# A change to a kernel

A Trainium2 kernel in Tile. Each change is traced through the code before it is run; then its result is given, and at the end why.

## The inputs

From the reference program:

~~~python
kernel_name = 'mk_hybrid_d1_jaxref_r4_5c9068'
~~~

The reference program's inputs, by name, type and shape:

~~~text
L0_attn_a_x: float32 [4, 1024, 256]
L0_attn_a_ln_gamma: float32 [256]
L0_attn_a_ln_beta: float32 [256]
L0_attn_a_w_qkv: float32 [256, 768]
L0_attn_a_b_qkv: float32 [768]
L0_attn_a_w_out: float32 [256, 256]
L0_attn_a_b_out: float32 [256]
L0_attn_b_Wk: float32 [64, 256]
L0_attn_b_Wv: float32 [64, 256]
L0_attn_b_Wq: float32 [64, 256]
L0_attn_b_Wo: float32 [256, 64]
L0_attn_b_ckw: float32 [64, 4]
L0_attn_b_ckb: float32 [64]
L0_attn_b_cvw: float32 [64, 4]
L0_attn_b_cvb: float32 [64]
L0_attn_b_cqw: float32 [64, 4]
L0_attn_b_cqb: float32 [64]
L0_attn_b_mW1: float32 [64, 64]
L0_attn_b_mW2: float32 [64, 64]
L0_attn_b_aW: float32 [64, 256]
L0_attn_b_ab: float32 [64]
L0_attn_b_eW: float32 [64, 256]
L0_attn_b_eb: float32 [64]
L0_attn_b_tW: float32 [64, 256]
L0_attn_b_tb: float32 [64]
L0_attn_b_norm_g: float32 [256]
L0_attn_b_gW: float32 [256, 256]
L0_attn_b_gb: float32 [256]
L0_ffn_weight: float32 [256, 256]
~~~

## The kernel

This version passes the check below. Parts that the changes do not touch are left out, as marked.

~~~python
from collections import deque
from contextlib import ExitStack
import concourse.bass as bass
import concourse.tile as tile
from concourse import mybir
from concourse.masks import make_identity
from concourse._compat import with_exitstack
F32 = mybir.dt.float32
AF = mybir.ActivationFunctionType
ALU = mybir.AluOpType
AX = mybir.AxisListType
PSUM = bass.MemoryType.PSUM
DRAM = bass.MemoryType.DRAM
P = 128
B, S, C = 4, 1024, 256
NT = S // P
H, HD = 16, 16
SL = 32
NG = H // 4
KR = HD + 1
VW = 8 * KR + SL - KR
D = 64
N5 = 512
EPS_LN = 1e-5
OWN = {mybir.EngineType.PE, mybir.EngineType.DVE, mybir.EngineType.Activation}
BLOCKS = ((0, 256), (256, 256), (512, 256), (768, 256))
@with_exitstack
def tile_hybrid(ctx: ExitStack, tc: tile.TileContext, x, ln_gamma, ln_beta, w_qkv, b_qkv, w_out, b_out,
# ... lines 29 to 31 left out
    V, G, A = nc.vector, nc.gpsimd, nc.scalar
    T = nc.tensor
    keep = ctx.enter_context(tc.tile_pool(name="keep", bufs=1))
    small = ctx.enter_context(tc.tile_pool(name="small", bufs=4))
    drk = ctx.enter_context(tc.tile_pool(name="drk", bufs=1, space=DRAM))
    drp = ctx.enter_context(tc.tile_pool(name="drp", bufs=2, space=DRAM))
    ident = keep.tile([P, P], F32, name="ident")
# ... lines 39 to 41 left out
    X = keep.tile([P, B, NT, C], F32, name="X")
    ffn = keep.tile([P, 2, C], F32, name="ffn")
    wo = keep.tile([P, 2, C], F32, name="wo")
    dq = [drk.tile([C, S], F32, name=f"dq{b}") for b in range(B)]
    dk = [drk.tile([C, S], F32, name=f"dk{b}") for b in range(B)]
    dv = [drk.tile([2, P, NT, VW], F32, name=f"dv{b}") for b in range(B)]
    dh = [drk.tile([P, 2, B, P], F32, name=f"dh{c}") for c in range(NT)]
    dzer = drk.tile([NG, N5], F32, name="dzer")
    def rsqrt(src, n, scale, eps, name):
        t = small.tile([P, 8], F32, tag="rs_in", name=f"rsi_{name}")
        r = small.tile([P, 8], F32, tag="rs_out", name=f"rso_{name}")
        V.tensor_scalar(t[:, :n], src, float(scale), float(eps), ALU.mult, ALU.add)
        G.tensor_tensor(out=r[:, :n], in0=t[:, :n], in1=nhalf[:, :n], op=ALU.pow)
        return r
    def norm_stats(src, n, name):
        st = small.tile([P, 4, 6], F32, tag="ln_st", name=f"st_{name}")
        mv = small.tile([P, 4, 2], F32, tag="ln_mv", name=f"mv_{name}")
        for i in range(n):
            V.bn_stats(st[:, i, :], src[i])
            V.bn_aggr(mv[:, i, :], st[:, i, :])
        r = rsqrt(mv[:, :n, 1], n, 1.0, EPS_LN, name)
# ... lines 63 to 73 stand in the diff
        return t.rearrange("p b t -> p (b t)")
    cst = ctx.enter_context(tc.tile_pool(name="cst2", bufs=1))
    wvk = cst.tile([P, 2, P], F32, name="wvk")
    wqq = cst.tile([P, 2, P], F32, name="wqq")
    wae = cst.tile([P, 2, P], F32, name="wae")
    wt = cst.tile([P, 2, D], F32, name="wt")
    woT = cst.tile([D, C], F32, name="woT")
    gwT = cst.tile([P, 2, C], F32, name="gwT")
    gb_bc = cst.tile([P, C], F32, name="gb_bc")
    cw_vk = cst.tile([P, 5], F32, name="cw_vk")
    cw_qq = cst.tile([P, 5], F32, name="cw_qq")
    b_ae = cst.tile([P, 1], F32, name="b_ae")
    b_t = cst.tile([P, 1], F32, name="b_t")
    off = cst.tile([P, 2], F32, name="off")
    ident4 = cst.tile([P, 4, P], F32, name="ident4")
    oa = cst.tile([D, P], F32, name="oa")
    oe = cst.tile([P, P], F32, name="oe")
    ot = cst.tile([P, 2], F32, name="ot")
# ... lines 92 to 97 stand in the diff
    xsp = ctx.enter_context(tc.tile_pool(name="xsp", bufs=1))
    def new_state(c):
        s1 = stp.tile([P, B, 2, D], F32, tag="s1", name=f"s1_{c}")
        s2 = stp.tile([P, B, D], F32, tag="s2", name=f"s2_{c}")
        w2 = stp.tile([D, B, D], F32, tag="w2", name=f"w2_{c}")
        return s1, s2, w2
    state = new_state(0)
    slp = ctx.enter_context(tc.tile_pool(name="slp", bufs=1))
    vp = ctx.enter_context(tc.tile_pool(name="vp", bufs=2))
    ngp = ctx.enter_context(tc.tile_pool(name="ngp", bufs=2))
    ptp = ctx.enter_context(tc.tile_pool(name="ptp", bufs=4))
    epp = ctx.enter_context(tc.tile_pool(name="epp", bufs=1))
    pools = {"a": ctx.enter_context(tc.tile_pool(name="asp", bufs=3))}
    dnp = ctx.enter_context(tc.tile_pool(name="dnp", bufs=2))
    aTp = ctx.enter_context(tc.tile_pool(name="aTp", bufs=3))
    taken = [0]
    banks = ExitStack()
    def share(**of):
        banks.close()
        for name, bufs in of.items():
            pools[name] = banks.enter_context(tc.tile_pool(name=f"ps_{name}{taken[0]}", bufs=bufs, space=PSUM))
    def mps(shape, name, columns=256):
        taken[0] += columns
        return pools["m"].tile(shape, F32, tag="m", name=name)
    kslots = [slp.tile([P, S], F32, name=f"kslot{i}") for i in range(5)]
    qslots = [slp.tile([P, N5], F32, name=f"qslot{i}") for i in range(3)]
# ... lines 124 to 126 left out
    units = [
        (k, b, tuple(range(g, g + N5 // w)))
        for k, (t0, w) in enumerate(BLOCKS)
# ... lines 130 to 135 left out
    for u, (k, b, gs) in enumerate(units):
        for e in range(len(gs)):
            k_slot[u, e] = len(k_slot) % len(kslots)
    def load_keys(u, groups):
        if u >= U:
            return
        k, b, gs = units[u]
# ... lines 143 to 149 left out
    def load_queries(u):
        if u >= U or u in qS:
            return
        k, b, gs = units[u]
        t0, w = BLOCKS[k]
# ... lines 155 to 162 left out
    def load_values(u):
        k, b, gs = units[u]
# ... lines 165 to 168 left out
    def maxima(u, n, pr):
        k, b, gs = units[u]
        j, hf = n // 2, n % 2
# ... lines 172 to 174 left out
        ps = pools["x"].tile([P, 2, N5], F32, tag="x", name=f"mx_{u}_{n}_{pr}")
# ... lines 176 to 198 left out
    def scores(u, kc, pr):
        k, b, gs = units[u]
        w = BLOCKS[k][1]
        ps = [mps([P, N5], f"sc_{u}_{kc}_{pr}") for e in range(2)]
# ... lines 203 to 209 left out
        pt = pts[u, kc, pr] = ptp.tile([P, 2, N5], F32, tag="pt", name=f"pt_{u}_{kc}_{pr}")
# ... lines 211 to 213 left out
    def weigh(u, kc, parts):
        k, b, gs = units[u]
# ... lines 216 to 228 left out
        if kc == NT - 1 and parts[-1] == 1:
            got_av[u] = pools["a"].tile([P, N5], F32, tag="a", name=f"a_{u}")
            V.tensor_copy(got_av[u], avs[u])
    got_av, outT = {}, {}
    def settle(u):
        k, b, gs = units[u]
        a, w = got_av.pop(u), BLOCKS[k][1]
        cc = gs[0] // 2
        if cc == 0:
            outT[k, b] = aTp.tile([P, 2, w], F32, tag="aT", name=f"aT_{k}_{b}")
# ... lines 239 to 243 left out
        for e in range(2):
            nc.sync.dma_start(t[e * D : (e + 1) * D, :], da[:, 1:KR, e * w : (e + 1) * w])
        yield 4
        rd = small.tile([P, 16], F32, tag="rd", name=f"rd_{u}")
        V.reciprocal(rd, dn)
        dd = drp.tile([4, N5], F32, tag="dd", name=f"dd_{u}")
        nc.sync.dma_start(dd.rearrange("i (x n) -> (i x) n", n=16), rd)
        rb = dnp.tile([P, w], F32, tag="rb", name=f"rb_{u}")
        for e in range(2):
            nc.sync.dma_start(
                rb[e * D : (e + 1) * D, :], dd[:, e * w : (e + 1) * w].unsqueeze(1).to_broadcast([4, HD, w])
            )
        yield 4
        V.tensor_mul(t, t, rb)
# ... lines 258 to 292 stand in the diff
        hnT = turned(hn, "hnT")
        yield 1
        V.tensor_add(Xi, Xi, times(hnT, ffn, "pf"))
# ... lines 296 to 315 stand in the diff
    def piece(lane):
        w = lanes[lane][0]
        n = taken[0]
        gap = next(w[0], None)
        used = taken[0] - n
        at["now"] += used / 1500
        if gap is None:
            lanes[lane].pop(0)
        else:
            w[1] = at["now"] + gap
        return used
    def beside(pace):
        at["due"] = min(at["due"] + pace, 1500)
        done = 0
        for lane in lanes:
            while lanes[lane] and lanes[lane][0][1] <= at["now"] and at["due"] >= 1 and done < 700:
                used = piece(lane)
                at["due"] -= used
                done += used
        return done
    def alone():
        while any(lanes.values()):
            due = [(w[0][1], lane) for lane, w in lanes.items() if w]
            at["now"] = max(at["now"], min(due)[0])
            piece(next(lane for t, lane in due if t <= at["now"]))
# ... lines 341 to 393 stand in the diff
                G.memset(r[:, :, 0:3], 0.0)
            else:
                G.tensor_copy(r[:, :, 0:3], carry[what])
# ... lines 397 to 432 stand in the diff
        V.memset(eta[:, :, 0:1], 0.0)
        V.memset(oma[:, :, 0:1], 0.0)
        def scan(dst, factor, added, r=slice(0, P)):
            V.tensor_tensor_scan(
                out=flat(dst)[r, :], data0=flat(factor)[r, :], data1=flat(added)[r, :], initial=0.0,
                op0=ALU.mult, op1=ALU.add,
            )
        scan(x1, eta, fe, slice(0, D))
        yield 1
        au1 = own("au1")
        scan(au1, oma, x1)
# ... lines 444 to 454 stand in the diff
        scan(ms, oma, ls)
        ps = mps(full, f"kqp_{c}", 560)
        for b in range(B):
            T.matmul(ps[:, b, :], lhsT=vk[D:, b, :], rhs=qq[D:, b, :], start=True, stop=True)
# ... lines 459 to 509 stand in the diff
        V.scalar_tensor_tensor(
            out=dra[:, 1], in0=prn, scalar=0.5, in1=nat[:, :, :D], op0=ALU.mult, op1=ALU.subtract
        )
        yield 1
        da = mps([P, B, D], f"da_{c}", 480)
# ... lines 515 to 521 stand in the diff
        n2 = small.tile([P, B], F32, tag="n2", name=f"n2_{c}")
        V.tensor_mul(n2, ss[:, 0, :], kk)
        V.tensor_mul(ss[:, 1, :], ss[:, 1, :], ss[:, 2, :])
# ... lines 525 to 581 stand in the diff
            piece("outputs")
        rp = mps([D, B, P], f"rp_{c}", 1120)
        for b in range(B):
            T.matmul(rp[:, b, :], lhsT=s2[:, b, :], rhs=hau[:, b, :], start=True, stop=False)
            T.matmul(rp[:, b, :], lhsT=rw[:, b, :], rhs=ahm[:, b, :], start=False, stop=True)
# ... lines 587 to 609 stand in the diff
                for cc in range(2):
                    T.matmul(
                        ps[:, e, :], lhsT=hidT[:, cc, p.start + e, :], rhs=gwT[:, cc, :], start=cc == 0, stop=cc == 1
                    )
# ... lines 614 to 642 stand in the diff
            for e in range(2):
# ... lines 644 to 651 stand in the diff
                ps = mps([P, P], f"{name}{cc}")
                T.transpose(ps[:, :rows], src[:rows, cc * P : (cc + 1) * P], ident[:rows, :rows])
                V.tensor_copy(dst[:, cc, :], ps[:, :rows])
        with nc.allow_non_contiguous_dma(reason="small constants"):
            for t, w_, b_, r in (
                (cw_vk, cvw, cvb, slice(0, D)), (cw_vk, ckw, ckb, slice(D, P)),
                (cw_qq, cqw, cqb, slice(0, D)), (cw_qq, cqw, cqb, slice(D, P)),
            ):
                nc.sync.dma_start(t[r, 0:4], w_)
                nc.sync.dma_start(t[r, 4:5], b_.rearrange("(p o) -> p o", o=1))
            nc.sync.dma_start(b_ae[:D, :], ab.rearrange("(p o) -> p o", o=1))
            nc.sync.dma_start(b_ae[D:, :], eb.rearrange("(p o) -> p o", o=1))
            nc.sync.dma_start(b_t[:D, :], tb.rearrange("(p o) -> p o", o=1))
            nc.sync.dma_start(b_t[D:, :], tb.rearrange("(p o) -> p o", o=1))
            ng_bc = sp.tile([P, C], F32, name="ng_bc")
# ... lines 667 to 670 left out
        for n, (dst, lo, hi) in enumerate(((wvk, Wv, Wk), (wqq, Wq, Wq), (wae, aW, eW))):
            t = sp.tile([P, C], F32, tag="nat", name=f"nat{n}")
# ... lines 673 to 676 left out
        tn = sp.tile([D, C], F32, tag="nat", name="tn")
# ... lines 678 to 684 left out
        for oc in range(2):
# ... lines 686 to 688 left out
            V.tensor_copy(woT[:, o], ps[:D, :])
            for ic in range(2):
                ps = mps([P, P], f"gwps{oc}{ic}")
                T.transpose(ps, gn[:, oc, ic * P : (ic + 1) * P], ident)
                V.tensor_tensor(out=gwT[:, ic, o], in0=ps, in1=ng_bc[:, o], op=ALU.mult)
            yield 1
        for i in range(4):
            G.tensor_copy(ident4[:, i, :], ident)
        G.memset(oa, -0.05 / D)
        G.memset(oe, 0.45 / D)
        G.memset(ot, 0.0)
        G.memset(ot[:D, 0:1], 1.0 / D)
        G.memset(ot[D:, 1:2], 1.0 / D)
        G.memset(off[:, 0:1], 0.95)
# ... lines 703 to 709 stand in the diff
        V.tensor_copy(j2[:D, :D], ident[:D, :D])
        V.tensor_copy(j2[D:, :D], ident[D:, D:])
        yield 1
        m1 = sp.tile([D, P], F32, name="m1")
        m2 = sp.tile([D, P], F32, name="m2")
        G.memset(m1, 0.0)
        G.memset(m2, 0.0)
        nc.sync.dma_start(m1[:, D:], mW1)
        nc.sync.dma_start(m2[:, :D], mW2)
        s1, s2, w2 = state
        ps1 = mps([P, D], "m1ps")
        T.transpose(ps1, m1, ident[:D, :D])
# ... lines 722 to 731 left out
    with tc.manual_schedule(engines=OWN):
        share(m=8)
        with ExitStack() as s1_:
# ... lines 735 to 739 left out
            hTp = s1_.enter_context(tc.tile_pool(name="hTp", bufs=1))
# ... lines 741 to 761 left out
            with tc.tile_pool(name="set", bufs=1) as sp:
# ... lines 763 to 795 left out
                ones = sp.tile([P, P], F32, name="ones")
# ... lines 797 to 819 left out
            def project(b):
                hT = hTp.tile([P, 2, S], F32, tag="hT", name=f"hT_{b}")
                for hf in range(2):
# ... lines 823 to 827 left out
                    mv = small.tile([P, 4, 2], F32, tag="ln_mv", name=f"mv_a{b}{hf}")
# ... lines 829 to 859 left out
                for n in (0, 2, 1, 3):
                    dst = (dq if n < 2 else dk)[b][(n % 2) * P : (n % 2) * P + P, :]
# ... lines 862 to 874 left out
                for i in range(0, NT, 2):
                    ps = mps([P, 2, C], f"vps_{b}_{i}", 1024)
                    for e in range(2):
                        o = (i + e) * P
                        for cc in range(2):
                            T.matmul(
                                ps[:, e, :], lhsT=hT[:, cc, o : o + P], rhs=wg[:, cc, 2 * C :],
                                start=cc == 0, stop=cc == 1,
                            )
                    for e in range(2):
                        V.tensor_copy(
                            vh[:, :, i + e, :, 1:], ps[:, e, :].rearrange("p (g h d) -> p g h d", g=2, d=HD)
                        )
                    yield 1
                for g in range(2):
                    nc.sync.dma_start(dv[b][g], v[:, g])
# ... lines 891 to 904 stand in the diff
            def settling(u):
                through("settle", lambda key: key <= u - 2)
                through("finish", lambda key: key <= u - 5)
                start("settle", settle(u), u)
            todo = deque((u, n) for u in range(U) for n in range(NT))
            LIGHT, PACE = 500, 1200
            LEAD = 3
            def half(u, kc, pr):
# ... lines 913 to 925 left out
            late = None
            n0 = sum(1 for k, _, _ in units if k == 0)
            def unit(u):
                nonlocal late
                for kc in range(NT):
                    if kc == 0:
                        load_keys(u + 1, range(1, 4))
                    if kc == 3:
                        if u + 2 < n0:
                            through("before", lambda key: key <= units[u + 2][1])
# ... lines 936 to 939 left out
                    for pr in range(2):
                        half(u, kc, pr)
                        if pr == 0:
                            light = beside(PACE) < LIGHT
                        if late is not None and (light or pr == 1):
                            weigh(*late, (pr,) if light else (0, 1))
                            at["now"] += 0.2 if light else 0.4
                            if late[1] == NT - 1 and pr == 1:
# ... lines 948 to 965 stand in the diff
                for u in range(2):
                    load_queries(u)
                    load_keys(u, range(2 - u))
                load_values(0)
                for b in range(1, B):
                    start("before", project(b), b)
                    if b == 2:
                        start("before", memory_setup(sp2), b)
                for _ in range(NT + LEAD):
# ... lines 975 to 978 left out
                    unit(u)
                through("before")
        with ExitStack() as ph:
            pools["wk"] = ph.enter_context(tc.tile_pool(name="wk", bufs=3))
            pools["lp"] = ph.enter_context(tc.tile_pool(name="lp", bufs=1))
            pools["op"] = ph.enter_context(tc.tile_pool(name="op", bufs=1))
            pools["hid"] = ph.enter_context(tc.tile_pool(name="hidp", bufs=2))
            start("memory", memory())
# ... lines 987 to 994 stand in the diff
_B = ['Wk', 'Wv', 'Wq', 'Wo', 'ckw', 'ckb', 'cvw', 'cvb', 'cqw', 'cqb', 'mW1', 'mW2', 'aW', 'ab', 'eW', 'eb', 'tW', 'tb',
      'norm_g', 'gW', 'gb']
_INS = [f'L0_attn_a_{n}' for n in _A] + [f'L0_attn_b_{n}' for n in _B] + ['L0_ffn_weight']
_OUTS = [((B, S, C), 'float32')]
def kernel(**inputs):
    import numpy as _np
    import concourse.bacc as _bacc
    import concourse.tile as _tile
    from concourse import mybir as _mybir
    from concourse.bass_utils import run_bass_kernel_spmd as _run
    nc = _bacc.Bacc("TRN2", target_bir_lowering=False, num_devices=1)
    arrays, args = {}, []
    for name in _INS:
        a = _np.ascontiguousarray(inputs[name])
        arrays[f"in_{name}_dram"] = a
        args.append(nc.dram_tensor(f"in_{name}_dram", a.shape, _mybir.dt.from_np(a.dtype), kind="ExternalInput").ap())
    for i, (shape, dtype) in enumerate(_OUTS):
        dt = _mybir.dt.from_np(_np.dtype(dtype))
        args.append(nc.dram_tensor(f"out_{i}_dram", shape, dt, kind="ExternalOutput").ap())
# ... lines 1014 to 1016 left out
    got = tuple(r.results[0][f"out_{i}_dram"] for i in range(len(_OUTS)))
    return got[0]
~~~

## The check

Each version is built for the chip and then run in the instruction-level simulator with its race detector on. The run must end, and the outputs must be finite and agree with the reference within bounds. A version can fail by a data race, a semaphore race, a deadlock, NaN or inf, wrong values, a read of memory that it has not written, or a refusal by the build. The simulator fills memory that was never written with NaN and refuses most reads of bytes that still belong to an earlier tile. Tile gives a tile its slot at its first write; tiles of one tag take their slots in the order in which the code first writes them, while other ready work may be reordered; a deadlock over slots is found when the kernel is built.

## Change 1, to the kernel above

~~~diff
--- before.py
+++ after.py
@@ -63,11 +63,15 @@
         nb = small.tile([P, 4], F32, tag="ln_nb", name=f"nb_{name}")
         G.tensor_mul(nb[:, :n], mv[:, :n, 0], r[:, :n])
         G.tensor_scalar(nb[:, :n], nb[:, :n], -1.0, None, ALU.mult)
-        return r, nb
+        return mv, r, nb
     def norm_apply(dst, src, rn, n):
-        r, nb = rn
+        mv, r, nb = rn
         for i in range(n):
             A.activation(dst[i], src[i], AF.Identity, scale=r[:, i : i + 1], bias=nb[:, i : i + 1])
+    def norm_apply_here(dst, src, rn, n):
+        mv, r, nb = rn
+        for i in range(n):
+            V.tensor_scalar(dst[i], src[i], mv[:, i, 0:1], r[:, i : i + 1], ALU.subtract, ALU.mult)
     def row(src):
         return src.rearrange("(o c) -> o c", o=1).partition_broadcast(P)
     def flat(t):
@@ -92,6 +96,7 @@
     j1 = cst.tile([P, P], F32, name="j1")
     j2 = cst.tile([P, P], F32, name="j2")
     thn = cst.tile([P, NT, B], F32, name="thn")
+    els = [cst.tile([P, B], F32, name=f"el{i}") for i in range(2)]
     fe = cst.tile([P, B, P], F32, name="fe")
     x1 = cst.tile([P, B, P], F32, name="x1")
     stp = ctx.enter_context(tc.tile_pool(name="stp", bufs=2))
@@ -258,35 +263,63 @@
         yield 1
         if cc == 1:
             ended(u)
+    def settle_here(u):
+        k, b, gs = units[u]
+        a, w = got_av.pop(u), BLOCKS[k][1]
+        at = pools["wk"].tile([P, 2, H // 2, HD], F32, tag="w", name="at_last")
+        tp = mps([P, 2, H // 2, SL], "tp_last")
+        for e in range(2):
+            for g in range(2):
+                T.transpose(
+                    tp[:, e, 4 * g : 4 * g + 4, :].rearrange("p h s -> p (h s)"),
+                    a[:, g * w + e * P : g * w + (e + 1) * P], ident,
+                )
+        rd = small.tile([P, 2, H // 2], F32, tag="rd", name="rd_last")
+        V.reciprocal(rd, tp[:, :, :, 0])
+        for e in range(2):
+            V.tensor_tensor(
+                out=at[:, e], in0=tp[:, e, :, 1:KR], in1=rd[:, e].unsqueeze(2).to_broadcast([P, H // 2, HD]), op=ALU.mult
+            )
+        ps = mps([P, 2, P], "aTp_last")
+        for e in range(2):
+            T.transpose(ps[:, e, :], at[:, e].rearrange("p h d -> p (h d)"), ident)
+            A.copy(outT[k, b][:, 1, e * P : (e + 1) * P], ps[:, e, :])
     xs_of = {}
-    def finish(b, t):
+    def finish(b, t, m=2, buf=None):
         k = max(i for i, (t0, w) in enumerate(BLOCKS) if t0 <= t * P)
         o = t * P - BLOCKS[k][0]
         n = f"{b}_{t}"
-        ts = range(2)
+        ts = range(m)
+        if buf is None:
+            def buf(tag, name):
+                return epp.tile([P, 2, C], F32, tag=tag, name=f"{name}_{n}")
         def turned(src, name):
-            ps = mps([P, 2, 2, P], f"{name}p_{n}", 256)
+            ps = mps([P, 2, m, P], f"{name}p_{n}", 256)
             for e in ts:
                 for cc in range(2):
                     T.transpose(ps[:, cc, e, :], src[:, e, cc * P : (cc + 1) * P], ident)
-            dst = epp.tile([P, 2, 2, P], F32, tag="tT", name=f"{name}_{n}")
+            if name == "hdT" and t in hids:
+                for e in ts:
+                    A.copy(hids[t + e][:, :, b, :], ps[:, :, e, :])
+                return hids[t][:, :, b : b + 1, :]
+            dst = buf("tT", name)[:, :m, :].rearrange("p e c -> p (e c)").rearrange("p (c e t) -> p c e t", c=2, e=m)
             A.copy(dst, ps)
             return dst
         def times(srcT, w, name):
-            ps = mps([P, 2, C], f"{name}_{n}", 1024)
+            ps = mps([P, m, C], f"{name}_{n}", 1024)
             for e in ts:
                 for cc in range(2):
                     T.matmul(ps[:, e, :], lhsT=srcT[:, cc, e, :], rhs=w[:, cc, :], start=cc == 0, stop=cc == 1)
             return ps
         def normed(name):
             src = [X[:, b, t + e, :] for e in ts]
-            hn = epp.tile([P, 2, C], F32, tag="hn", name=f"{name}_{n}")
-            rn = norm_stats(src, 2, f"{name}{n}")
+            hn = buf("hn", name)
+            rn = norm_stats(src, m, f"{name}{n}")
             yield 1
-            norm_apply([hn[:, e, :] for e in ts], src, rn, 2)
+            (norm_apply if m > 1 else norm_apply_here)([hn[:, e, :] for e in ts], src, rn, m)
             return hn
-        Xi = X[:, b, t : t + 2, :]
-        aT = outT[k, b][:, :, o : o + 2 * P].rearrange("p c (e t) -> p c e t", e=2)
+        Xi = X[:, b, t : t + m, :]
+        aT = outT[k, b][:, :, o : o + m * P].rearrange("p c (e t) -> p c e t", e=m)
         V.tensor_add(Xi, Xi, times(aT, wo, "po"))
         hn = yield from normed("hn")
         yield 2
@@ -296,20 +329,25 @@
         hd = yield from normed("hd")
         yield 2
         hdT = turned(hd, "hdT")
-        for e in ts:
-            nc.sync.dma_start(dh[t + e][:, :, b, :], hdT[:, :, e, :])
+        if t not in hids:
+            for e in ts:
+                nc.sync.dma_start(dh[t + e][:, :, b, :], hdT[:, :, e, :])
         yield 1
         through("before", lambda key: key <= 2)
         if k not in xs_of:
+            through("theta")
             xs_of[k] = xsp.tile([P, BLOCKS[k][1] // P, 2, P], F32, tag="xs", name=f"xs_{k}")
         hf = slice(D * (b // 2), D * (b // 2) + D)
-        tps = mps([P, 2, P], f"tps_{n}", 512)
+        tps = mps([P, m, P], f"tps_{n}", 512)
         for cc in range(2):
             T.matmul(tps[hf], lhsT=wt[:, cc, :], rhs=hdT[:, cc], start=cc == 0, stop=cc == 1)
-        A.activation(xs_of[k][hf, o // P : o // P + 2, b % 2, :], tps[hf], AF.Identity, bias=b_t[hf])
+        A.activation(xs_of[k][hf, o // P : o // P + m, b % 2, :], tps[hf], AF.Identity, bias=b_t[hf])
         yield 1
     carry = {}
-    lanes = {"settle": [], "finish": [], "memory": [], "outputs": [], "before": []}
+    got = [{} for c in range(NT)]
+    lanes = {name: [] for name in (
+        "settle", "finish", "theta", "memory", "ready", "answers", "last", "outputs", "before"
+    )}
     at = {"now": 0.0, "due": 0}
     def start(lane, gen, key=None):
         lanes[lane].append([gen, at["now"], key])
@@ -341,53 +379,57 @@
     def through(lane, first=lambda key: True):
         while lanes[lane] and first(lanes[lane][0][2]):
             piece(lane)
-    def theta(k):
-        xs = xs_of.pop(k)
-        n = BLOCKS[k][1] // P
-        for h in range(0, n, 2):
-            xh = xs[:, h : h + 2].rearrange("p c b t -> p (c b t)")
-            u = pools["wk"].tile([P, N5], F32, tag="w", name=f"u_{k}_{h}")
-            V.scalar_tensor_tensor(out=u, in0=xh, scalar=-1.0, in1=xh, op0=ALU.mult, op1=ALU.min)
-            A.activation(u, u, AF.Exp)
-            w = pools["wk"].tile([P, N5], F32, tag="w", name=f"w_{k}_{h}")
-            V.tensor_scalar(w, u, 1.0, None, ALU.add)
-            yield 1
-            V.scalar_tensor_tensor(out=u, in0=w, scalar=-1.0, in1=u, op0=ALU.add, op1=ALU.subtract)
-            A.activation(w, w, AF.Ln)
-            G.tensor_sub(w, w, u)
-            V.scalar_tensor_tensor(out=w, in0=xh, scalar=0.0, in1=w, op0=ALU.max, op1=ALU.add)
-            yield 2
-            ps = mps([P, 2, 2, 2], f"thp_{k}_{h}", 256)
-            for c in range(2):
-                for b in range(2):
-                    o = (2 * c + b) * P
-                    T.matmul(ps[:, c, :, b], lhsT=w[:, o : o + P], rhs=ot, start=True, stop=True)
-            c0 = BLOCKS[k][0] // P + h
-            V.tensor_scalar(
-                thn[:, c0 : c0 + 2, :], ps.rearrange("p c h b -> p c (h b)"), -0.01, None, ALU.mult
-            )
-            yield 1
+    def theta(k, cs):
+        xh = xs_of[k][:, cs].rearrange("p c b t -> p (c b t)")
+        m = cs.stop - cs.start
+        u, w = (
+            pools["lp"].tile([P, N5], F32, tag=f"th{name}", name=f"{name}_{k}_{cs.start}")[:, : 2 * m * P]
+            for name in "uw"
+        )
+        V.scalar_tensor_tensor(out=u, in0=xh, scalar=-1.0, in1=xh, op0=ALU.mult, op1=ALU.min)
+        yield 1
+        A.activation(u, u, AF.Exp)
+        yield 1
+        V.tensor_scalar(w, u, 1.0, None, ALU.add)
+        V.scalar_tensor_tensor(out=u, in0=w, scalar=-1.0, in1=u, op0=ALU.add, op1=ALU.subtract)
+        yield 1
+        A.activation(w, w, AF.Ln)
+        G.tensor_sub(w, w, u)
+        yield 1
+        V.scalar_tensor_tensor(out=w, in0=xh, scalar=0.0, in1=w, op0=ALU.max, op1=ALU.add)
+        yield 2
+        ps = mps([P, m, 2, 2], f"thp_{k}_{cs.start}", 256)
+        for c in range(m):
+            for b in range(2):
+                o = (2 * c + b) * P
+                T.matmul(ps[:, c, :, b], lhsT=w[:, o : o + P], rhs=ot, start=True, stop=True)
+        c0 = BLOCKS[k][0] // P + cs.start
+        V.tensor_scalar(thn[:, c0 : c0 + m, :], ps.rearrange("p c h b -> p c (h b)"), -0.01, None, ALU.mult)
+        yield 1
     def load_hid(c):
         while c - 2 in hids:
             piece("outputs")
         t = hids[c] = pools["hid"].tile([P, 2, B, P], F32, tag="hid", name=f"hid_{c}")
         nc.sync.dma_start(t, dh[c])
+        got[c]["hid"] = True
     hids = {}
-    def chunk(c, box):
-        wk, lp = pools["wk"], pools["lp"]
-        full = [P, B, P]
-        def work(name):
-            return wk.tile(full, F32, tag="w", name=f"{name}_{c}")
-        def own(name, shape=full, tag=None):
-            return lp.tile(shape, F32, tag=tag or name, name=f"{name}_{c}")
+    full = [P, B, P]
+    def work(name, c):
+        return pools["wk"].tile(full, F32, tag="w", name=f"{name}_{c}")
+    def shared(name, c, shape=full, tag=None):
+        return pools["lp"].tile(shape, F32, tag=tag or name, name=f"{name}_{c}")
+    def outer(dst, rows, factors):
+        for e in range(2):
+            G.tensor_mul(dst[:, :, e * D : (e + 1) * D], rows, factors[:, :, e : e + 1].to_broadcast([P, B, D]))
+    def prepare(c, g, own):
+        wk = pools["wk"]
         hidT = hids[c]
         def projected(w, name):
             ps = mps(full, f"{name}_{c}", 1024)
             for cc in range(2):
                 T.matmul(ps, lhsT=w[:, cc, :], rhs=hidT[:, cc], start=cc == 0, stop=cc == 1)
             return ps
-        got = {}
-        for what, w, cw in (("vk", wvk, cw_vk), ("qq", wqq, cw_qq)):
+        def convolved(what, w, cw):
             ps = projected(w, f"{what}ps")
             r = wk.tile([P, B, P + 3], F32, tag="w", name=f"r{what}_{c}")
             if c == 0:
@@ -397,36 +439,42 @@
             A.copy(r[:, :, 3:], ps)
             carry[what] = small.tile([P, B, 3], F32, tag=f"cy{what}", name=f"cy{what}_{c}", bufs=2)
             G.tensor_copy(carry[what], r[:, :, P : P + 3])
-            y = got[what] = own(what)
+            y = own(what)
             A.activation(y, r[:, :, 0:P], AF.Identity, scale=cw[:, 0:1], bias=cw[:, 4:5])
             for j in range(1, 4):
                 V.scalar_tensor_tensor(
                     out=y, in0=r[:, :, j : j + P], scalar=cw[:, j : j + 1], in1=y, op0=ALU.mult, op1=ALU.add
                 )
-            yield 0
-        vk, qq = got["vk"], got["qq"]
-        ps = projected(wae, "aeps")
-        sg = work("sg")
-        A.activation(sg, ps, AF.Tanh, bias=b_ae, scale=0.5)
+            g[what] = y
+            return y
+        vk = convolved("vk", wvk, cw_vk)
         yield 1
         ps = mps(full, f"natp_{c}", 256)
         for b in range(B):
             T.transpose(ps[:, b, :], vk[:, b, :], ident)
         nat = own("nat")
         A.copy(nat, ps)
-        sq = wk.tile([P, B, D], F32, tag="w", name=f"sqk_{c}")
+        sq = own("ms")[:, :, :D]
         G.tensor_mul(sq, nat[:, :, D:], nat[:, :, D:])
+        g["nat"] = nat
+        yield 0
+        qq = convolved("qq", wqq, cw_qq)
         kk = small.tile([P, B], F32, tag="kk", name=f"kk_{c}")
         V.tensor_reduce(kk, sq, AX.X, ALU.add)
+        g["kk"] = kk
         yield 0
+        ps = projected(wae, "aeps")
+        sg = own("kqm")
+        A.activation(sg, ps, AF.Tanh, bias=b_ae, scale=0.5)
+        yield 1
         pa = mps(full, f"pa_{c}", 512)
         T.matmul(flat(pa), lhsT=oa, rhs=flat(sg)[:D, :], start=True, stop=True)
-        oma = own("oma", tag="m1")
+        oma = own("m1")
         A.activation(oma, pa, AF.Identity, bias=off[:, 0:1])
         yield 0
         pe = mps(full, f"pe_{c}", 256)
         T.matmul(flat(pe), lhsT=oe[D:, :], rhs=flat(sg)[D:, :], start=True, stop=True)
-        eta = own("eta", tag="m2")
+        eta = own("m2")
         A.activation(eta, pe, AF.Identity, bias=off[:, 1:2])
         V.tensor_copy(fe[:, :, 0:1], eta[:, :, 0:1])
         V.tensor_copy(x1[D:, :, 0:1], oma[D:, :, 0:1])
@@ -444,11 +492,11 @@
         au2 = own("au2")
         nc.sync.dma_start(au2[:D], au1[D:])
         nc.sync.dma_start(au2[D:], au1[:D])
-        el = small.tile([P, B], F32, tag="el", name=f"el_{c}")
+        el = els[c % 2]
         with nc.allow_non_contiguous_dma(reason="a column"):
             nc.sync.dma_start(el[D:, :], x1[:D, :, P - 1])
         yield 1
-        ls = work("ls")
+        ls = own("dzw")
         scan(ls, eta, ident4)
         yield 1
         ms = own("ms")
@@ -459,51 +507,52 @@
         kqm = own("kqm")
         V.tensor_mul(kqm, ps, ms)
         G.tensor_mul(qq, qq, au1)
+        if c + 1 < NT:
+            lm, ml = (small.tile([P, B, 2], F32, tag=name, name=f"{name}_{c}") for name in ("lm", "ml"))
+            for n, t in ((0, ls), (1, ms)):
+                G.tensor_copy(lm[:, :, n], t[:, :, P - 1])
+                G.tensor_copy(ml[:, :, 1 - n], t[:, :, P - 1])
+            xl = small.tile([P, B], F32, tag="xl", name=f"xl_{c}")
+            G.tensor_copy(xl, x1[:, :, P - 1])
+            kl = shared("kl", c)
+            outer(kl, nat[:, :, D:], lm)
+            g.update(ml=ml, kl=kl, xl=xl, el=el, au1=au1)
+        g.update(au2=au2, ms=ms, kqm=kqm)
+        yield 0
+    def until(g, *names):
+        while any(name not in g for name in names):
+            yield 0.5
+    def advance(c, g, box, own):
         last = c + 1 == NT
-        if not last:
-            lT = small.tile([P, B], F32, tag="lT", name=f"lT_{c}")
-            G.tensor_copy(lT, ls[:, :, P - 1])
-            mT = small.tile([P, B], F32, tag="mT", name=f"mT_{c}")
-            G.tensor_copy(mT, ms[:, :, P - 1])
-            kl = own("kl")
-            for t, o in ((lT, 0), (mT, D)):
-                G.tensor_mul(kl[:, :, o : o + D], nat[:, :, D:], t.unsqueeze(2).to_broadcast([P, B, D]))
-            ds = []
-            for name, j, au, xe in (("d1", j1, au1, x1[:, :, P - 1 : P]), ("d2", j2, au2, el.unsqueeze(2))):
-                d = own(name)
-                t = work(f"{name}t")
-                h = slice(0, D) if name == "d1" else slice(D, P)
-                G.tensor_mul(d, j.unsqueeze(1).to_broadcast(full), au[:, :, P - 1 : P].to_broadcast(full))
-                G.tensor_mul(t[h], ident.unsqueeze(1).to_broadcast(full)[h], xe[h].to_broadcast([D, B, P]))
-                G.tensor_add(d[h], d[h], t[h])
-                ds.append(d)
-            d1, d2 = ds
-        yield 0
-        s1, s2, w2 = box["state"]
+        yield from until(g, "vk")
+        vk = g["vk"]
+        s1, s2, w2 = g["state"] = box["state"]
         zT = mps([D, B, P], f"zT_{c}", 560)
         for b in range(B):
             T.matmul(zT[:, b, :], lhsT=s1[D:, b, 0, :], rhs=vk[D:, b, :], start=True, stop=True)
-        aT = own("aT", [D, B, P])
+        aT = g["aT"] = own("aT")[:D]
         A.activation(aT, zT, AF.Tanh, scale=0.5)
         V.scalar_tensor_tensor(out=aT, in0=aT, scalar=1.0, in1=zT, op0=ALU.add, op1=ALU.mult)
         yield 0
         zn = mps([P, B, D], f"zn_{c}", 480)
         for b in range(B):
             T.matmul(zn[:, b, :], lhsT=vk[D:, b, :], rhs=s1[D:, b, 0, :], start=True, stop=True)
-        dra = own("dra", [P, 3, B, D])
-        sn = own("sn", [P, B, D])
+        dra = shared("dra", c, [P, 3, B, D])
+        sn = shared("sn", c, [P, B, D])
         A.activation(sn, zn, AF.Tanh, scale=0.5)
         V.scalar_tensor_tensor(out=dra[:, 2], in0=sn, scalar=1.0, in1=zn, op0=ALU.add, op1=ALU.mult)
-        t1 = own("t1", [P, B, D])
+        t1 = shared("t1", c, [P, B, D])
         V.scalar_tensor_tensor(out=t1, in0=sn, scalar=-1.0, in1=dra[:, 2], op0=ALU.add, op1=ALU.mult)
         V.scalar_tensor_tensor(out=t1, in0=t1, scalar=-0.5, in1=sn, op0=ALU.mult, op1=ALU.add)
         yield 1
         prT = mps([D, B, P], f"prT_{c}", 560)
         for b in range(B):
             T.matmul(prT[:, b, :], lhsT=s2[:D, b, :], rhs=aT[:, b, :], start=True, stop=True)
-        rT = own("rT", [D, B, P], tag="sq")
+        rT = shared("rT", c, [D, B, P], tag="sq")
         V.scalar_tensor_tensor(out=rT, in0=prT, scalar=0.5, in1=vk[:D], op0=ALU.mult, op1=ALU.subtract)
         yield 0
+        yield from until(g, "nat")
+        nat = g["nat"]
         prn = mps([P, B, D], f"prn_{c}", 480)
         for b in range(B):
             T.matmul(prn[:, b, :], lhsT=aT[:, b, :], rhs=s2[:D, b, :], start=True, stop=True)
@@ -515,7 +564,9 @@
         for b in range(B):
             T.matmul(da[:, b, :], lhsT=rT[:, b, :], rhs=w2[:, b, :], start=True, stop=True)
         V.scalar_tensor_tensor(out=dra[:, 0], in0=t1, scalar=1.0, in1=da, op0=ALU.add, op1=ALU.mult)
-        sq = own("sq", [P, 3, B, D])
+        yield from until(g, "kk")
+        kk = g["kk"]
+        sq = shared("sq", c, [P, 3, B, D])
         A.activation(sq, dra, AF.Square)
         ss = small.tile([P, 3, B], F32, tag="ss", name=f"ss_{c}")
         V.tensor_reduce(ss, sq, AX.X, ALU.add)
@@ -525,57 +576,76 @@
         V.tensor_add(n2, n2, ss[:, 1, :])
         V.tensor_scalar(n2, n2, 0.01, 1e-12, ALU.mult, ALU.max)
         G.tensor_tensor(out=n2, in0=n2, in1=nhalf[:, :B], op=ALU.pow)
-        yield 1
+        if not last:
+            yield from until(g, "kl")
+            kept = []
+            for name, src, f in (
+                ("s1a", s1[:, :, 0, :], g["au1"][:, :, P - 1 : P]), ("s1e", s1[:, :, 0, :], g["xl"].unsqueeze(2)),
+                ("s2a", s2, g["au2"][:, :, P - 1 : P]), ("s2e", s2, g["el"].unsqueeze(2)),
+            ):
+                t = shared(name, c, [P, B, D])
+                G.tensor_mul(t, src, f.to_broadcast([P, B, D]))
+                kept.append(t)
+        yield 1
+        yield from until(g, "theta", "kqm")
         wt_ = small.tile([P, B], F32, tag="wt", name=f"wt_{c}")
         V.scalar_tensor_tensor(out=wt_, in0=n2, scalar=1.0, in1=thn[:, c, :], op0=ALU.min, op1=ALU.mult)
-        dzw = own("dzw", [P, B, 2, D])
+        dzw = g["dzw"] = own("dzw").rearrange("p b (e d) -> p b e d", e=2)
         wb = wt_.unsqueeze(2).to_broadcast([P, B, D])
         V.tensor_mul(dzw[:, :, 0, :], dra[:, 0], wb)
         G.tensor_copy(dzw[:, :, 1, :], dzw[:, :, 0, :])
-        rw = own("rw", [P, B, D])
+        rw = g["rw"] = shared("rw", c, [P, B, D], tag=f"rw{c % 2}")
         V.tensor_mul(rw, dra[:, 1], wb)
         if not last:
-            al = work("al")
-            for t, o in ((mT, 0), (lT, D)):
-                G.tensor_mul(al[:, :, o : o + D], dra[:, 2], t.unsqueeze(2).to_broadcast([P, B, D]))
-        yield 2
+            al = work("al", c)
+            outer(al, dra[:, 2], g["ml"])
+        yield 1
         if not last:
             after = new_state(c + 1)
-            p2 = mps([P, B, D], f"p2_{c}", 960)
-            for b in range(B):
-                T.matmul(p2[:, b, :], lhsT=d2[:, b, :], rhs=s2[:, b, :], start=True, stop=False)
-                T.matmul(p2[:, b, :], lhsT=al[:, b, :], rhs=rw[:, b, :], start=False, stop=True)
-            A.copy(after[1], p2)
-            yield 0
-            p1 = mps([P, B, D], f"p1_{c}", 960)
-            for b in range(B):
-                T.matmul(p1[:, b, :], lhsT=d1[:, b, :], rhs=s1[:, b, 0, :], start=True, stop=False)
-                T.matmul(p1[:, b, :], lhsT=kl[:, b, :], rhs=dzw[:, b, 0, :], start=False, stop=True)
+            def states(name, ones, kept, left, right):
+                ps = mps([P, B, D], f"{name}_{c}", 1000)
+                o = ps.rearrange("p b d -> p (b d)")
+                T.matmul(o, lhsT=ones, rhs=kept[0].rearrange("p b d -> p (b d)"), start=True, stop=False)
+                for b in range(B):
+                    T.matmul(
+                        ps[:, b, :], lhsT=left[:, b, :], rhs=right[:, b, :], start=False, stop=False, skip_group_check=True
+                    )
+                T.matmul(o, lhsT=ident, rhs=kept[1].rearrange("p b d -> p (b d)"), start=False, stop=True)
+                return ps
+            p1 = states("p1", j1, kept[:2], g["kl"], dzw[:, :, 0, :])
             V.tensor_copy(after[0][:, :, 0, :], p1)
             A.copy(after[0][:, :, 1, :], p1)
             yield 0
+            p2 = states("p2", j2, kept[2:], al, rw)
+            A.copy(after[1], p2)
+            yield 0
+            pw = mps([D, B, D], f"pw_{c}", 160)
+            for b in range(B):
+                T.transpose(pw[:, b, :], after[1][:D, b, :], ident[:D, :D])
+            A.copy(after[2], pw)
+            box["state"] = after
+            yield 0
+        g["through"] = True
+    def retrieve(c, g, box, own):
+        yield from until(g, "through", "kqm")
+        s1, s2, w2 = g["state"]
+        qq, kqm, ms, au2, aT, dzw, rw = (g[name] for name in ("qq", "kqm", "ms", "au2", "aT", "dzw", "rw"))
         hp_ = mps(full, f"hp_{c}", 1120)
         for b in range(B):
             T.matmul(hp_[:, b, :], lhsT=s1[:, b].rearrange("p e o -> p (e o)"), rhs=qq[:, b, :], start=True, stop=False)
             T.matmul(
                 hp_[:, b, :], lhsT=dzw[:, b].rearrange("p e o -> p (e o)"), rhs=kqm[:, b, :], start=False, stop=True
             )
-        h = own("h", tag="m1")
+        h = own("m1")
         A.activation(h, hp_, AF.Tanh, scale=0.5)
         V.scalar_tensor_tensor(out=h, in0=h, scalar=1.0, in1=hp_, op0=ALU.add, op1=ALU.mult)
-        hau = own("hau", tag="m2")
+        hau = own("m2")
         G.tensor_mul(hau, h, au2)
-        if not last:
-            pw = mps([D, B, D], f"pw_{c}", 160)
-            for b in range(B):
-                T.transpose(pw[:, b, :], after[1][:D, b, :], ident[:D, :D])
-            A.copy(after[2], pw)
-            box["state"] = after
         yield 1
         ah = mps(full, f"ah_{c}", 560)
         for b in range(B):
             T.matmul(ah[:, b, :], lhsT=aT[:, b, :], rhs=h[:D, b, :], start=True, stop=True)
-        ahm = work("ahm")
+        ahm = work("ahm", c)
         V.tensor_mul(ahm, ah, ms)
         yield 1
         while ("ret", c - 1) in box:
@@ -587,23 +657,13 @@
         ret = box["ret", c] = pools["op"].tile([D, B, P], F32, tag="ret", name=f"ret_{c}")
         A.activation(ret, rp, AF.Copy, scale=0.5)
         yield 0
-    def output(c, box):
-        op = pools["op"]
-        ret, hidT = box["ret", c], hids[c]
-        o2 = op.tile([P, B, C], F32, tag="o2", name=f"o2_{c}")
-        gt = op.tile([P, B, C], F32, tag="gt", name=f"gt_{c}")
+    def output(c, box, groups, op, add):
+        yield from until(got[c], "hid")
+        hidT = hids[c]
+        o2 = op("o2", c)
+        gt = op("gt", c)
         ss = small.tile([P, B], F32, tag="oss", name=f"oss_{c}")
         pairs = [slice(0, 2), slice(2, 4)]
-        for p in pairs:
-            ps = mps([P, 2, C], f"ops_{c}_{p.start}", 512)
-            for e in range(2):
-                T.matmul(ps[:, e, :], lhsT=ret[:, p.start + e, :], rhs=woT, start=True, stop=True)
-            A.copy(o2[:, p, :], ps)
-            for b in (p.start, p.start + 1):
-                A.activation(gt[:, b, :], o2[:, b, :], AF.Square, accum_out=ss[:, b : b + 1])
-            if p is pairs[1]:
-                box.pop(("ret", c))
-            yield 0
         for p in pairs:
             ps = mps([P, 2, C], f"gps_{c}_{p.start}", 1024)
             for e in range(2):
@@ -614,29 +674,51 @@
             V.tensor_tensor(
                 out=gt[:, p, :], in0=ps, in1=gb_bc.unsqueeze(1).to_broadcast([P, 2, C]), op=ALU.add
             )
-            if p is pairs[1]:
+            if p is pairs[1] and c + 2 < NT:
                 hids.pop(c)
             yield 0
-        r = rsqrt(ss, B, 1.0 / C, 1e-6, f"o{c}")
-        yield 1
-        for b in range(B):
-            V.scalar_tensor_tensor(
-                out=gt[:, b, :], in0=o2[:, b, :], scalar=r[:, b : b + 1], in1=gt[:, b, :], op0=ALU.mult, op1=ALU.mult
+        while ("ret", c) not in box:
+            yield 1
+        ret = box["ret", c]
+        for p in pairs:
+            ps = mps([P, 2, C], f"ops_{c}_{p.start}", 512)
+            for e in range(2):
+                T.matmul(ps[:, e, :], lhsT=ret[:, p.start + e, :], rhs=woT, start=True, stop=True)
+            A.copy(o2[:, p, :], ps)
+            for b in (p.start, p.start + 1):
+                junk = pools["op"].tile([P, C], F32, tag="junk", name=f"junk_{c}_{b}")
+                A.activation(junk, o2[:, b, :], AF.Square, accum_out=ss[:, b : b + 1])
+            if p is pairs[1]:
+                box.pop(("ret", c))
+            yield 0
+        r, rn = {}, {}
+        for q in groups:
+            r[q.start] = rsqrt(ss[:, q], q.stop - q.start, 1.0 / C, 1e-6, f"o{c}_{q.start}")
+        yield 1
+        for q in groups:
+            for b in range(q.start, q.stop):
+                o = b - q.start
+                V.scalar_tensor_tensor(
+                    out=gt[:, b, :], in0=o2[:, b, :], scalar=r[q.start][:, o : o + 1], in1=gt[:, b, :],
+                    op0=ALU.mult, op1=ALU.mult,
+                )
+            add(X[:, q, c, :], X[:, q, c, :], gt[:, q, :])
+            if add is not V.tensor_add:
+                yield 2
+            rn[q.start] = norm_stats([X[:, b, c, :] for b in range(q.start, q.stop)], q.stop - q.start, f"e{c}_{q.start}")
+            yield 1
+        for q in groups:
+            (norm_apply_here if q.start else norm_apply)(
+                [o2[:, b, :] for b in range(q.start, q.stop)], [X[:, b, c, :] for b in range(q.start, q.stop)],
+                rn[q.start], q.stop - q.start,
             )
-        Xc = X[:, :, c, :]
-        G.tensor_add(Xc, Xc, gt)
-        yield 2
-        xb = [X[:, b, c, :] for b in range(B)]
-        rn = norm_stats(xb, B, f"e{c}")
-        yield 1
-        norm_apply([o2[:, b, :] for b in range(B)], xb, rn, B)
-        yield 2
+            yield 2 if q is groups[-1] and add is not V.tensor_add else 0
         for p in pairs:
             ps = mps([P, 2, 2, P], f"oth_{c}_{p.start}", 256)
             for e in range(2):
                 for cc in range(2):
                     T.transpose(ps[:, cc, e, :], o2[:, p.start + e, cc * P : (cc + 1) * P], ident)
-            hT = op.tile([P, 2, 2, P], F32, tag="hT", name=f"ohT_{c}_{p.start}")
+            hT = pools["op"].tile([P, 2, 2, P], F32, tag="hT", name=f"ohT_{c}_{p.start}")
             A.copy(hT, ps)
             yield 1
             pf = mps([P, 2, C], f"opf_{c}_{p.start}", 1024)
@@ -644,8 +726,10 @@
                 for cc in range(2):
                     T.matmul(pf[:, e, :], lhsT=hT[:, cc, e, :], rhs=ffn[:, cc, :], start=cc == 0, stop=cc == 1)
             V.tensor_add(gt[:, p, :], X[:, p, c, :], pf)
+            if len(groups) > 1 or p is pairs[1]:
+                q = p if len(groups) > 1 else slice(0, B)
+                nc.sync.dma_start(out[q, c * P : (c + 1) * P, :].rearrange("b p c -> p b c"), gt[:, q, :])
             yield 1
-        nc.sync.dma_start(out[:, c * P : (c + 1) * P, :].rearrange("b p c -> p b c"), gt)
     def memory_setup(sp):
         def transposed(dst, src, rows, name):
             for cc in range(2):
@@ -703,7 +787,7 @@
         G.memset(off[:, 1:2], 0.5)
         G.memset(fe, 0.0)
         G.memset(x1, 0.0)
-        for t in (j1, j2):
+        for t in (j1, j2, *els):
             G.memset(t, 0.0)
         V.tensor_copy(j1[:D, D:], ident[:D, :D])
         V.tensor_copy(j1[D:, D:], ident[D:, D:])
@@ -891,14 +975,17 @@
             for _ in project(0):
                 pass
             left = [B * (w // P) for t0, w in BLOCKS]
+            def thetas(k, cs):
+                yield from theta(k, cs)
+                for c in range(NT)[BLOCKS[k][0] // P :][cs]:
+                    got[c]["theta"] = True
             def ended(u):
                 k, b, gs = units[u]
                 def tile_of(t):
                     yield from finish(b, t)
                     left[k] -= 2
                     if left[k] == 0:
-                        yield from theta(k)
-                        left[k] = None
+                        start("theta", thetas(k, slice(0, BLOCKS[k][1] // P)))
                 t0, w = BLOCKS[k]
                 for t in range(t0 // P, (t0 + w) // P, 2):
                     start("finish", tile_of(t), u)
@@ -948,18 +1035,68 @@
                                 settling(late[0])
                     late = (u, kc)
             box = {"state": state}
+            def to_put(c):
+                return lambda name, c: pools["op"].tile([P, B, C], F32, tag=name, name=f"{name}_{c}")
             def memory():
-                for k, (t0, w) in enumerate(BLOCKS):
-                    while left[k] is not None:
+                for k, (t0, w) in enumerate(BLOCKS[:-1]):
+                    while left[k]:
                         yield 1
                     c0, c1 = t0 // P, (t0 + w) // P
                     load_hid(c0)
                     for c in range(c0, c1):
-                        yield from chunk(c, box)
-                        start("outputs", output(c, box))
+                        def own(name):
+                            return shared(name, c)
+                        yield from prepare(c, got[c], own)
+                        yield from advance(c, got[c], box, own)
+                        yield from retrieve(c, got[c], box, own)
+                        start("outputs", output(c, box, [slice(0, B)], to_put(c), G.tensor_add))
                         if c + 1 < c1:
                             load_hid(c + 1)
                             yield 1
+            def rest():
+                k, (t0, w) = len(BLOCKS) - 1, BLOCKS[-1]
+                cs = range(t0 // P, (t0 + w) // P)
+                for c in cs:
+                    hids[c] = ptp.tile([P, 2, B, P], F32, tag="pt", name=f"hid_{c}")
+                    nc.sync.dma_start(hids[c][:, :, : B - 1, :], dh[c][:, :, : B - 1, :])
+                spare = [t[:, i * N5 : (i + 1) * N5] for t in kslots for i in range(2)] + qslots
+                def owner(c):
+                    held = {}
+                    def own(name):
+                        if c == cs[0]:
+                            return shared(name, c)
+                        if name not in held:
+                            held[name] = spare.pop().rearrange("p (b t) -> p b t", b=B)
+                        return held[name]
+                    return own
+                own = {c: owner(c) for c in cs}
+                def tile_of(c):
+                    held = spare.pop(0).rearrange("p (e c) -> p e c", c=C)
+                    buf = None if c == cs[0] else lambda tag, name: held[:, tag == "tT" :, :]
+                    yield from finish(B - 1, c, 1, buf)
+                    got[c]["hid"] = True
+                    start("theta", thetas(k, slice(c - cs[0], c - cs[0] + 1)))
+                def ready():
+                    for c in cs:
+                        yield from until(got[c], "hid")
+                        yield from prepare(c, got[c], own[c])
+                def chain():
+                    for c in cs:
+                        yield from advance(c, got[c], box, own[c])
+                def answers():
+                    for c in cs:
+                        yield from retrieve(c, got[c], box, own[c])
+                for c in cs:
+                    start("finish", tile_of(c))
+                start("memory", chain())
+                start("answers", answers())
+                start("ready", ready())
+                for c in cs:
+                    if c + 1 < NT:
+                        start("outputs", output(c, box, [slice(0, B)], to_put(c), G.tensor_add))
+                    else:
+                        of = lambda name, c: ptp.tile([P, B, C], F32, tag="pt", name=f"{name}_{c}")
+                        start("last", output(c, box, [slice(0, 2), slice(2, 4)], of, V.tensor_add))
             share(x=2, av=1, m=3)
             with ExitStack() as ph:
                 sp2 = ph.enter_context(tc.tile_pool(name="set2", bufs=1))
@@ -987,8 +1124,10 @@
             for u in range(n0, U):
                 unit(u)
             weigh(*late, (0, 1))
-            settling(late[0])
+            through("settle")
             share(m=8)
+            settle_here(late[0])
+            rest()
             alone()
             banks.close()
 _A = ['x', 'ln_gamma', 'ln_beta', 'w_qkv', 'b_qkv', 'w_out', 'b_out']
~~~

### Trace

1. Hunks in order.
 - `norm_stats` also returns `mv`; new `norm_apply_here` on Vector.
 - `els`: two [P,4] columns in `cst`.
 - `settle_here`: last unit by PE transposes; tags `w`, `rd`, `m`.
 - `finish` gains `m`, `buf`, and a direct write into `hids`.
 - Lanes `theta`, `ready`, `answers`, `last`; `got` flags per chunk.
 - `theta` moves to `lp` tags `thu`/`thw`.
 - `chunk` splits into `prepare`, `advance`, `retrieve`; `d1`, `d2` become four scaled states.
 - `output` reorders: gate first, `junk` for squares, groups.
 - `rest` serves chunks 6 and 7, with `ptp` for both and `kslots`, `qslots` for chunk 7.
 - The ending calls `through("settle")`, `settle_here`, `rest`.

2. `settle_here`. Is the right unit settled? `settling(late[0])` inside `unit` has already started `settle(U-2)`, and `through("settle")` drains it, so `outT[3,3]` exists from cc 0. The last unit has groups 2 and 3 and w = 256. `tp` is [128,2,8,32], 512 fp32, one bank. Transpose (e,g) reads `a[:, g*256+e*128 : +128]` and writes 128 columns of heads 4g to 4g+3. Slot 0 is the denominator and 1:17 the values, as `da[:, 1:KR]` had it. All 32 rows per head are filled, since VW = 151 leaves a full 32-wide slice for the last head. Vector reads one PSUM input per instruction. The local `at` hides the clock only within this function, which calls no `piece`.

3. `finish` with m = 1. Its `tT` is `held[:, True:, :]`, that is [P,1,256], regrouped to [P,2,1,128]; `hn` is row 0 of the same slice. They do not overlap. `tensor_scalar` takes two fp32 [P,1] scalars, subtract mean then multiply by r: the same normalisation. `hdT` becomes `hids[t][:, :, 3:4, :]`, so the matmul's rhs [P,1,128] fits `tps[hf]` [64,1,128].

4. Could an older `finish` with m = 2 still be pending when `rest` sets `hids[6]`? It would then return a one-tile view for a two-tile `tps`, and `dh` for that b would be loaded too early. The b = 2 tile is started by unit U-3. The drain on entering the last unit covers only keys up to U-7, so `beside` must emit the rest. `settle(U-3)` starts one unit before the last, and has about 9 units of delay; `finish` needs about 7 to its `hdT`. Two attention units offer 32 calls of `beside` at pace 1200, and finish has nearly the top lane priority. Whether `half` advances the clock lies in left-out lines 913 to 925. The printed lines show no missed deadline, but no drain closes it either; it remains a risk.

5. Spare slices: five `kslots` give ten halves, plus three `qslots`, 13. Chunk 7 asks for vk, nat, ms, qq, kqm, m1, m2, au1, au2, dzw, aT: 11. Two `tile_of` generators pop one each from the front. 11 + 2 = 13, exactly enough. All attention use is emitted earlier, and Tile tracks accesses to these same tiles.

6. Reused names. `sq = own("ms")` is read by the reduction into `kk` before `ms` is scanned. `sg` in `kqm` is read by `pa` and `pe` before `kqm` is multiplied. `ls` in `dzw` is read by the scan of `ms` and by the copies into `lm` and `ml`; `advance` takes `dzw` only after the `kqm` flag. `m1` and `m2` become `h` and `hau` after all scans. For the one-slot shared tags, every reader of the old tile is emitted before the new first write.

7. Could `ready` prepare chunk 6 before memory finishes chunk 5? Then `carry` would be stale if chunk 5's convolutions were not yet emitted, and the one-slot `ms` could lock. `ready` waits for `got[6]["hid"]`, set after a whole `finish(3,6)` of roughly ten time units. The memory lane precedes it in priority, and has most of block 3 for chunks 4 and 5: about 18k columns each against about 19k per unit of pacing. This ordering is by pace too; nothing printed shows it being broken.

8. State algebra. Formerly d1 = j1 scaled by au1's last column plus identity scaled by x1's. Scaling the rows of s1 first gives the same sum. `xl` rows 64 up at column 127 are zero from `memset(x1)`; `els` rows below 64 are zeroed as well. `ml` index 0 holds ms and index 1 ls, matching the old (mT,0),(lT,D). In `states` the first matmul opens all 256 columns with start, and the later ones accumulate. The Trainium skill says `first_mm` clears the bank's bits over the quadrants written; there is only one such matmul here, so no group is reset midway.

9. Slots across lanes. `w` has three: `al` and `ahm` may span yields, and each `r` lives inside one piece. That totals 3. `rw` alternates between two tags. `pt` has four: hids 6, hids 7, and the last chunk's `o2` and `gt`. State 7 replaces state 5, whose retrieval sits earlier in the memory lane. `op`'s single `hT` may alternate between `outputs` and `last`: a copy of hT_7_0 waits for opf_6_0, whose PE matmuls need the already issued hT_6_0 copy and, with PE in `OWN`, must not stand behind PE work that waits for the hT_7_0 copy. Emitted so, no cycle.

10. Lane waits. `until` yields 0.5, so `beside` leaves the lane. `load_hid(c)` pumps output c-2, whose `ret` exists because `retrieve` preceded `start`. `retrieve(7)` pumps `outputs`, where output 6 is still queued while its `ret` is in the box. `through("theta")` meets no `until`. The `theta` flags for 6 and 7 come after their own `finish`.

11. `output`: `junk` takes the squares so that `gt` keeps the gate. The groups cover b 0 to 3, local index `o = b - q.start`, and `out[q]` is written once per pair. GpSimd touches only SBUF.

12. Space: `d1` and `d2` (4 KiB) become four 1 KiB states; thu/thw add 4 KiB, `junk` 1 and `rw` 1, small tags little. The total cannot be formed.

13. Nothing followed to a failure. The riskiest new access is the load of `dh[c][:, :, : B - 1, :]` in `rest`, resting on `finish` having priority in `beside`; next is the order of chunk 5 before 6, held by `until(got[c], "hid")`. The forecast is a pass.

Verdict before the run: it passes the check (chance of passing: 72 in 100).

### Result

The version passed the check. It also gave the right result on a Trainium2 chip.

## Why change 1 passed

A near version deadlocked:

~~~text
DeadlockException: Deadlock detected!
Tile rqq_7_14384 (needed by I-14385, InstTensorCopy from kernel.py::429) is waiting for a slot of tag 'w' of pool 'wk' (bufs=3); all of that tag's slots are held by sqk_7_14379, u_3_1_14311, w_3_1_14312.
If the tiles on a line above must be live at the same time, raise bufs= for their tag or give some of them another tag.
  line 1142, in kernel: with _tile.TileContext(nc) as tc:
~~~

From that version to this one (the hunks that bear on the fault; 11 others are left out):

~~~diff
--- before.py
+++ after.py
@@ -377,13 +384,17 @@
         m = cs.stop - cs.start
         u, w = (
-            pools["wk"].tile([P, N5], F32, tag="w", name=f"{name}_{k}_{cs.start}")[:, : 2 * m * P] for name in "uw"
+            pools["lp"].tile([P, N5], F32, tag=f"th{name}", name=f"{name}_{k}_{cs.start}")[:, : 2 * m * P]
+            for name in "uw"
         )
         V.scalar_tensor_tensor(out=u, in0=xh, scalar=-1.0, in1=xh, op0=ALU.mult, op1=ALU.min)
+        yield 1
         A.activation(u, u, AF.Exp)
+        yield 1
         V.tensor_scalar(w, u, 1.0, None, ALU.add)
-        yield 1
         V.scalar_tensor_tensor(out=u, in0=w, scalar=-1.0, in1=u, op0=ALU.add, op1=ALU.subtract)
+        yield 1
         A.activation(w, w, AF.Ln)
         G.tensor_sub(w, w, u)
+        yield 1
         V.scalar_tensor_tensor(out=w, in0=xh, scalar=0.0, in1=w, op0=ALU.max, op1=ALU.add)
         yield 2
@@ -446,5 +455,5 @@
         nat = own("nat")
         A.copy(nat, ps)
-        sq = wk.tile([P, B, D], F32, tag="w", name=f"sqk_{c}")
+        sq = own("ms")[:, :, :D]
         G.tensor_mul(sq, nat[:, :, D:], nat[:, :, D:])
         g["nat"] = nat
@@ -456,5 +465,5 @@
         yield 0
         ps = projected(wae, "aeps")
-        sg = work("sg", c)
+        sg = own("kqm")
         A.activation(sg, ps, AF.Tanh, bias=b_ae, scale=0.5)
         yield 1
@@ -488,5 +497,5 @@
             nc.sync.dma_start(el[D:, :], x1[:D, :, P - 1])
         yield 1
-        ls = work("ls", c)
+        ls = own("dzw")
         scan(ls, eta, ident4)
         yield 1
@@ -579,5 +588,5 @@
                 kept.append(t)
         yield 1
-        yield from until(g, "theta")
+        yield from until(g, "theta", "kqm")
         wt_ = small.tile([P, B], F32, tag="wt", name=f"wt_{c}")
         V.scalar_tensor_tensor(out=wt_, in0=n2, scalar=1.0, in1=thn[:, c, :], op0=ALU.min, op1=ALU.mult)
~~~

The tightest place is tag `w` of pool `wk` (bufs=3) once `ready`, `memory`, `answers` and `theta` interleave. The message for the near version shows `rqq_7` waiting while `sqk_7`, `u_3_1` and `w_3_1` hold all three slots.

There `sqk_7` was written before `convolved("qq", ...)`, but its reader `V.tensor_reduce(kk, sq, ...)` comes after the convolution's Vector multiply-adds, which read `rqq_7`. With DVE in `OWN` for the manual schedule, that reduction likely cannot pass them, so `sqk_7` cannot free first. `u_3_1` and `w_3_1` span the yields of `theta`; their last readers were likely emitted later still.

This version removes all three holders. `theta` uses `pools["lp"]` with tags `thu` and `thw`, and `sq = own("ms")[:, :, :D]` borrows a buffer not yet needed. `sg` moves to `kqm` and `ls` to `dzw`. Left in `w` are the `r` tiles, each written and read between two yields, `al`, `ahm`, and `at_last`, used up inside `settle_here`. `until(g, "theta", "kqm")` keeps `advance` from taking `dzw` while `ls` is still needed.

The rule is in the code and the message: at most three live tiles of the tag, and, when a tile asks for a slot, not all of the slots held by tiles whose release waits behind it.

The trace in hindsight. Step 9 decided it: `r` within one piece plus `al` and `ahm` fit three slots. It omitted `at_last`, and no step linked moving `theta` and `sq` off `w` to the deadlock avoided.

Step 3 is false in scope: "Its `tT` is `held[:, True:, :]`" holds for chunk 7 only; chunk 6 has `buf = None` and takes an `epp` tile. Step 11's "once per pair" likewise holds for chunk 7 only; with one group, a single DMA writes all four b. Step 13's "held by `until(got[c], "hid")`" is false: `tile_of` sets that flag after `finish`, not chunk 5, so only pace orders chunk 5 before `ready` prepares chunk 6, as step 7 said.

Recounted and right: 11 names plus 2 pops make 13 slices; chunk columns sum to 17,808 with output; `pt` four.

Step 4's 32 calls are not in the printed lines. `beside(PACE)` stands under `if pr == 0`, which gives 8 calls a unit and 16 over two units, so step 7's 19k columns per unit become 9,600. Only a call in a left-out line could restore those figures.

Steps 4 and 7 rested on pacing with lines 913 to 925 left out, and step 4 also on the unit order; step 6's "every reader" for chunk 6 leans on the same pacing. The pass settles these for this schedule only.

To carry over. When a change lets generators interleave over one small tile tag, list for each tile whether its last reader is emitted before or after the next first write of that tag, including tiles held across yields.
